# Quantised context mixing, LoRA-routed FFN, grouped cross-attention and expert-gated layer

A Trainium2 kernel in raw Bass, and a series of changes to it. Each change is traced through the code, then its result is given.

The kernel builds one in-order instruction list per engine with `op` and `dma`; each call queues its semaphore waits and then an instruction with one optional increment, and the token it returns is a semaphore name with a count. Float32 operands are split by `copy_hi` and `sub_lo` into a high and a low part, and `mm3` adds three products of those parts in a PSUM bank. The first stage makes K and V for two batches, stores them in DRAM scratch through `khl`, and interleaves layernorm, the quantised product and the routed FFN; the second runs 64 batch-head passes of attention, and the third runs the expert-gated layer. The stages reuse the same SBUF, since `two` and `three` are laid out one over the other. The dictionary `free` keeps, for each buffer or bank, the tokens that its next writer has to wait for.

## The inputs

The reference program's inputs, by name, type and shape:

~~~text
x: float32 [2, 512, 1024]
ctx_4096: float32 [2, 1024, 1024]
mask_BxSxS2_ff0: float32 [2, 512, 1024]
L0_xattn_x1_scale: float32 [1]
L0_xattn_x1_zp: float32 [1]
L0_xattn_x2_scale: float32 [1]
L0_xattn_x2_zp: float32 [1]
L0_ffn_W: float32 [1024, 1024]
L0_ffn_b: float32 [1024]
L0_ffn_A: float32 [8, 16, 1024]
L0_ffn_B: float32 [8, 1024, 16]
L0_ffn_router_W: float32 [8, 1024]
L0_ffn_router_b: float32 [8]
L1_xattn_wq: float32 [1024, 4096]
L1_xattn_wk: float32 [1024, 1024]
L1_xattn_wv: float32 [1024, 1024]
L1_xattn_wo: float32 [4096, 1024]
L1_ffn_W_up: float32 [1024, 1024]
L1_ffn_gate_w: float32 [4, 1024]
L1_ffn_expert_bias: float32 [4]
L1_ffn_lora_A: float32 [4, 8, 1024]
L1_ffn_lora_B: float32 [4, 1024, 8]
~~~

## The kernel

This version passes the check below. Parts that the changes do not touch are left out, as marked.

~~~python
from contextlib import ExitStack
import concourse.bass as bass
from concourse import mybir
F32 = mybir.dt.float32
F32R = mybir.dt.float32r
BF16 = mybir.dt.bfloat16
ALU = mybir.AluOpType
ACT = mybir.ActivationFunctionType
AX = mybir.AxisListType.X
MAGIC = 12582912.0
EPS = 1e-5
LOWEST = -3.4028234663852886e38
SP, PE, DV, AC, PO = "sync", "tensor", "vector", "scalar", "gpsimd"
class Queues:
    def __init__(self, nc, ctx):
        self.nc, self.ctx = nc, ctx
        self.q = {e: [] for e in (SP, PE, DV, AC, PO)}
        self.sems, self.count = {}, {}
    def op(self, eng, fn, w=(), s=None, inc=1):
        for name, value in w:
            self.q[eng].append((name, value, None))
        if s is None:
            self.q[eng].append((None, 0, fn))
            return None
        if s not in self.sems:
            self.sems[s] = self.ctx.enter_context(self.nc.semaphore(s))
            self.count[s] = 0
        self.count[s] += inc
        sem = self.sems[s]
        self.q[eng].append((None, 0, lambda e: fn(e).then_inc(sem, inc)))
        return (s, self.count[s])
    def dma(self, dst, src, w=(), s=None, eng=SP):
        return self.op(eng, lambda e: e.dma_start(dst, src), w, s, 16)
    def emit(self, eng, e):
# ... lines 35 to 41 left out
def fl(ap):
    return ap.rearrange("p a b -> p (a b)")
def f32(ap):
    return ap.bitcast(F32)
def build(nc, A, out):
    with ExitStack() as ctx:
        build_in(nc, ctx, A, out)
def build_in(nc, ctx, A, out):
    Q = Queues(nc, ctx)
    op, dma = Q.op, Q.dma
    def alloc(stack, name, shape, dt=F32):
        return stack.enter_context(nc.sbuf_tensor(name, shape, dt))
    ps = ctx.enter_context(nc.psum_tensor("ps", [128, 8, 512], F32))
    k_d = nc.dram_tensor("k_scratch", [16, 128, 2, 1024], F32, kind="Internal").ap()
    v_d = nc.dram_tensor("v_scratch", [16, 128, 2, 1024], F32, kind="Internal").ap()
    h_d = nc.dram_tensor("h_scratch", [2, 128, 8, 2, 512], F32, kind="Internal").ap()
    x2_d = nc.dram_tensor("x2_scratch", [8, 128, 1024], F32, kind="Internal").ap()
    x3_d = nc.dram_tensor("x3_scratch", [8, 128, 1024], F32, kind="Internal").ap()
    def bank(b):
        return ps[:, b, :]
    def pair(b):
        return fl(ps[:, b:b + 2, :])
    def copy_hi(dst, src, w, s):
        return op(AC, lambda e: e.copy(dst, src), w, s)
    def sub_lo(eng, dst, src, hi, w, s):
        return op(eng, lambda e: e.tensor_tensor(dst, src, f32(hi), ALU.subtract), w, s)
    def tt(dst, a, b, o, w, s, eng=DV):
        return op(eng, lambda e: e.tensor_tensor(dst, a, b, o), w, s)
    def tsc(dst, a, s1, s2, o1, o2, w, s):
        if o2 is None:
            return op(DV, lambda e: e.tensor_scalar(dst, a, s1, None, o1), w, s)
        return op(DV, lambda e: e.tensor_scalar(dst, a, s1, s2, o1, o2), w, s)
    def stt(dst, a, sc, b, o1, o2, w, s):
        return op(DV, lambda e: e.scalar_tensor_tensor(out=dst, in0=a, scalar=sc, in1=b, op0=o1, op1=o2), w, s)
    def mm(dst, l, r, start, stop, w=(), s=None):
        return op(PE, lambda e: e.matmul(dst, l, r, start=start, stop=stop), w, s)
    def mm3(dst, lh, ll, rh, rl, start, stop, w=(), s=None):
        mm(dst, ll, rh, start, False, w)
        mm(dst, lh, rl, False, False)
        return mm(dst, lh, rh, False, stop, (), s)
    def transpose(dst, src, ident, w=(), s=None):
        return op(PE, lambda e: e.transpose(dst, src, ident), w, s)
    identf = alloc(ctx, "identf", [128, 128])
# ... lines 85 to 87 left out
    ln_n = [0]
    def layernorm(x, dst, w, wdst, s):
        c = sm[:, ln_n[0] % 4, :]
        ln_n[0] += 1
# ... lines 92 to 101 left out
    def rope(src, cos, sin, u, t, w, wu, s):
        tt(u, src, cos, ALU.mult, w + wu, None)
        tt(t[0:64], src[64:128], sin[64:128], ALU.mult, (), None)
        return tt(t[64:128], src[0:64], sin[0:64], ALU.mult, (), s)
    NR = 3
# ... lines 107 to 133 left out
    one.close()
    two = ExitStack()
    hTa = alloc(two, "hTa", [128, 4, 2, 512], F32R)
    wqh = alloc(two, "wqh", [128, 3, 512], F32R)
    wql = alloc(two, "wql", [128, 3, 512], F32R)
    araw = alloc(two, "araw", [128, 4, 512])
    hTb = alloc(two, "hTb", [128, 4, 2, 512], F32R)
    ksb = alloc(two, "ksb", [128, 2, 2, 1024], F32R)
    mask = alloc(two, "mask", [128, 4, 1024])
    psb = alloc(two, "psb", [128, 3, 1024])
    qsb = alloc(two, "qsb", [128, 2, 2, 512], F32R)
    pth = alloc(two, "pth", [128, 8, 512], F32R)
    ptl = alloc(two, "ptl", [128, 8, 512], F32R)
    vsb = alloc(two, "vsb", [128, 2, 1024], F32R)
    cosq = alloc(two, "cosq", [128, 512])
    sinq = alloc(two, "sinq", [128, 512])
    osb = alloc(two, "osb", [128, 2, 2, 2, 512], F32R)
    woh = alloc(two, "woh", [128, 2, 2, 512], F32R)
    wol = alloc(two, "wol", [128, 2, 2, 512], F32R)
    ua = alloc(two, "ua", [128, 512])
    ta = alloc(two, "ta", [128, 512])
    rb = alloc(two, "rb", [128, 512])
    xa = alloc(two, "xa", [128, 4, 1024])
    st = alloc(two, "st", [128, 4, 16])
    two.close()
    three = ExitStack()
    upa = alloc(three, "upa", [128, 2, 2, 1024], F32R)
    upb = alloc(three, "upb", [128, 1, 2, 1024], F32R)
    ag_raw = alloc(three, "ag_raw", [128, 288])
    agh = alloc(three, "agh", [128, 8, 36], F32R)
    agl = alloc(three, "agl", [128, 8, 36], F32R)
    alloc(three, "pad0", [128, 160])
    raw3 = alloc(three, "raw3", [128, 2, 1024])
    upc = alloc(three, "upc", [128, 2, 2, 1024], F32R)
    upd = alloc(three, "upd", [128, 1, 2, 1024], F32R)
    h4 = alloc(three, "h4", [128, 2, 1024])
    x3 = alloc(three, "x3", [128, 3, 1024])
    lbr = alloc(three, "lbr", [128, 1024])
    h4h = alloc(three, "h4h", [128, 2, 8, 128], F32R)
    h4l = alloc(three, "h4l", [128, 2, 8, 128], F32R)
    alloc(three, "pad1", [128, 1024])
    upe = alloc(three, "upe", [128, 2, 2, 1024], F32R)
    lbh = alloc(three, "lbh", [128, 1024], F32R)
    lbl = alloc(three, "lbl", [128, 1024], F32R)
    y = alloc(three, "y", [128, 2, 1024])
    zs = alloc(three, "zs", [128, 2, 128])
    zth = alloc(three, "zth", [128, 2, 128], F32R)
    ztl = alloc(three, "ztl", [128, 2, 128], F32R)
    g_sb = alloc(three, "g_sb", [128, 2, 32])
    eb = alloc(three, "eb", [128, 8])
    three.close()
    def x_tile(i):
        return x_lo[:, i, :] if i < 4 else x_hi[:, i - 4, :]
    def slot(i, hl):
        s = i % 9
        if s == 6:
            return spare[:, hl, :]
        return slots[:, s if s < 6 else s - 1, hl, :]
    free = {}
    def fr(key):
        return list(free.get(key, []))
    n_raw = [0]
    def load_split(src, hi, lo, w, eng=PO):
        r = n_raw[0] % NR
        n_raw[0] += 1
        d = dma(raw[:, r, :], src, fr(("raw", r)), f"d_raw{r}")
        h = copy_hi(hi, raw[:, r, :], [d] + w, "a_hi")
        l = sub_lo(eng, lo, raw[:, r, :], hi, [h] + w, "p_lo" if eng == PO else "v_lo")
        free[("raw", r)] = [l]
        return [h, l]
    tok_c = {}
    def load_c(i, eng=PO):
        src = A["ctxT"][i // 8, i % 8] if i < 16 else A["W"][i - 16]
        tok_c[i] = load_split(src, slot(i, 0), slot(i, 1), fr(("c", i % 9)), eng)
    units = [(b, g, kind) for b in range(2) for g in range(8) for kind in "kv"]
    tok_w = {}
    def load_w(n, eng=PO):
        if n < 32:
            b, g, kind = units[n]
            src = A["wk" if kind == "k" else "wv"][g]
        else:
            src = A["loraA"] if n == 32 else A["loraB"]
        tok_w[n] = load_split(src, wh[:, n % 2, :], wl[:, n % 2, :], fr(("w", n % 2)), eng)
# ... lines 217 to 219 left out
    for k in range(1, 8):
        load_c(k, DV if k % 2 else PO)
    t_cos = [dma(cosk[:, :], A["cosk"], (), "d_cosk"), dma(sink[:, :], A["sink"], (), "d_sink")]
    t_id = dma(identf[:, :], A["identf"], (), "d_identf")
    t_idb = [dma(identb[:, :], A["identb"], (), "d_identb"), dma(onesb[:, :], A["onesb"], (), "d_onesb")]
    t_sc = dma(scal[:, 0:4], A["scal"], (), "d_scal")
# ... lines 226 to 234 left out
    kv_n = [0]
    tok_kd, tok_vd = {}, {}
    late = []
    def kv_products(group):
        banks = [(kv_n[0] + j) % 4 for j in range(len(group))]
        last = {}
        for k in range(8):
            for j, (n, half) in enumerate(group):
                b, bk = units[n][0], banks[j]
                c = b * 8 + k
                rh = slot(c, 0)[:, half * 512:half * 512 + 512]
                rl = slot(c, 1)[:, half * 512:half * 512 + 512]
                lh, ll = wh[:, n % 2, k * 128:k * 128 + 128], wl[:, n % 2, k * 128:k * 128 + 128]
                end = n % 16 == 15 and half == 1
                last[j] = mm3(bank(bk), lh, ll, rh, rl, k == 0, k == 7,
                              tok_w[n] + tok_c[c] + (fr(("b", bk)) if k == 0 else []),
                              "t_kv" if k == 7 or end else None)
                if end:
                    free[("c", c % 9)] = [last[j]]
        for j, (n, half) in enumerate(group):
            free[("w", n % 2)] = [last[j]]
        return [(n, half, banks[j], last[j]) for j, (n, half) in enumerate(group)]
    def kv_store(n, half, bk, t):
        b, g, kind = units[n]
        o = kv_n[0] % 2
        kv_n[0] += 1
        u = u_sb[:, o, :]
        if kind == "k":
            cs = slice(half * 512, half * 512 + 512)
            tr = rope(bank(bk), cosk[:, cs], sink[:, cs], u, t_sb[:, :], [t] + t_cos + fr("t"), fr(("u", o)), "v_kr")
            free[("b", bk)] = [tr]
            tu = tt(u, u, t_sb[:, :], ALU.add, [tr], "p_ku", eng=PO)
            free["t"] = [tu]
            th = copy_hi(khl[:, o, 0, :], u, [tu] + fr(("khl", o)), "a_khi")
            tl = sub_lo(PO, khl[:, o, 1, :], u, khl[:, o, 0, :], [th] + fr(("khl", o)), "p_klo")
            free[("u", o)] = [tl]
            td = dma(k_d[b * 8 + g, :, :, cs], f32(khl[:, o, :, :]), [th, tl], f"d_khl{o}")
            free[("khl", o)] = [td]
            tok_kd.setdefault(b * 8 + g, []).append(td)
            return
        tu = op(AC, lambda e: e.copy(u, bank(bk)), [t] + fr(("u", o)), "a_vt")
        free[("b", bk)] = [tu]
        def finish():
            for j in range(4):
                t2 = transpose(ps[:, 6, j * 128:j * 128 + 128], u[:, j * 128:j * 128 + 128], identf[:, :],
                               [tu, t_id] + fr(("b", 6)), "t_vtr" if j == 3 else None)
            free[("u", o)] = [t2]
            th = copy_hi(khl[:, o, 0, :], bank(6), [t2] + fr(("khl", o)), "a_khi")
            tl = sub_lo(DV, khl[:, o, 1, :], bank(6), khl[:, o, 0, :], [th] + fr(("khl", o)), "v_klo")
            free[("b", 6)] = [tl]
            td = dma(v_d[b * 8 + g, :, :, half * 512:half * 512 + 512], f32(khl[:, o, :, :]), [th, tl], f"d_khl{o}")
            free[("khl", o)] = [td]
            tok_vd.setdefault(b * 8 + g, []).append(td)
        late.append(finish)
    temps = [(tmp[:, k, :], []) for k in range(3)]
    def take():
        return temps.pop(0)
    def give(t, toks):
        temps.append((t, toks))
    R = small[:, 0:8]
    def quantise(q, src, rs, z, dst, w, wd, s):
        t = tsc(q, src, scal[:, rs:rs + 1], scal[:, z:z + 1], ALU.mult, ALU.add, w, "v_q")
        t2 = tsc(q, q, MAGIC, MAGIC, ALU.add, ALU.max, [t], "v_q")
        t3 = tsc(dst, q, MAGIC + 255.0, -(MAGIC + 128.0), ALU.min, ALU.add, [t2] + wd, s)
        return t, t3
    tok_a1T, tok_bq = [], {}
    n_a = [0]
    def background_x(b):
        pend = []
        for i in range(4):
            tile = b * 4 + i
            h, wh_ = take()
            th = layernorm(x_tile(tile), h, t_x[tile], wh_, "v_h")
            yield
            while pend:
                pend.pop(0)()
            a = n_a[0] % 2
            n_a[0] += 1
            av = a_sb[:, a, :]
            _, ta_ = quantise(h, h, 4, 1, av, [th, t_s], fr(("a", a)), "v_a")
            give(h, [ta_])
            t = op(AC, lambda e, av=av, tile=tile: e.activation(av, av, ACT.Copy, accum_out=R[:, tile:tile + 1]),
                   [ta_], "a_rs")
            tsc(R[:, tile:tile + 1], R[:, tile:tile + 1], scal[:, 7:8], None, ALU.mult, None, [t], "v_rs")
            def turn(i=i, a=a, t=t):
                pb = bank(7).bitcast(BF16)
                for k8 in range(8):
                    t2 = transpose(pb[:, k8 * 128:k8 * 128 + 128], a_sb[:, a, k8 * 128:k8 * 128 + 128], identb[:, :],
                                   [t] + t_idb + fr(("b", 7)), "t_atr" if k8 == 7 else None)
                free[("a", a)] = [t2]
                t2 = op(AC, lambda e: e.copy(a1T[:, :, i * 128:i * 128 + 128],
                                             pb.rearrange("p (k t) -> p k t", k=8)),
                        [t2] + fr("a1T"), "a_a1T")
                free[("b", 7)] = [t2]
                tok_a1T.append(t2)
            pend.append(turn)
            yield
        while pend:
            pend.pop(0)()
    def background_c(b):
        for k in range(8):
            r = n_raw[0] % NR
            n_raw[0] += 1
            d = dma(raw[:, r, :], A["ctx"][b, k], fr(("raw", r)), f"d_raw{r}")
            _, tq = quantise(raw[:, r, :], raw[:, r, :], 5, 3, bq[:, k, :], [d, t_s], fr("bq"), "v_bq")
            free[("raw", r)] = [tq]
            tok_bq[k] = tq
            yield
    def l0_product(b):
        w = list(tok_a1T) + list(tok_bq.values()) + t_idb
        for nh in range(2):
            for k in range(8):
                t = mm(bank(4 + nh), onesb[:, :], bq[:, k, nh * 512:nh * 512 + 512], k == 0, k == 7,
                       w + fr(("b", 4 + nh)), "t_l0" if k == 7 else None)
            t_c = tsc(ctab[:, nh * 512:nh * 512 + 512], bank(4 + nh), scal[:, 6:7], scal[:, 9:10], ALU.mult, ALU.add,
                      [t], "v_ctab")
            free[("b", 4 + nh)] = [t_c]
        for n in range(8):
            i, nh = n // 2, n % 2
            tile, bk = b * 4 + i, 4 + n % 2
            for k in range(8):
                t = mm(bank(bk), a1T[:, k, i * 128:i * 128 + 128], bq[:, k, nh * 512:nh * 512 + 512],
                       k == 0, k == 7, fr(("b", bk)), "t_l0" if k == 7 else None)
            q, wq_ = take()
            xs = x_tile(tile)[:, nh * 512:nh * 512 + 512]
            t2 = stt(q[:, 0:512], bank(bk), R[:, tile:tile + 1], ctab[:, nh * 512:nh * 512 + 512], ALU.add, ALU.add,
                     [t, t_c] + wq_, "v_l0")
            free[("b", bk)] = [t2]
            t3 = stt(xs, q[:, 0:512], scal[:, 8:9], xs, ALU.mult, ALU.add, [t2], "v_l0")
            give(q, [t3])
            t_x[tile] = [t3]
        free["bq"] = free["a1T"] = [t]
        tok_a1T.clear()
        free["ctab"] = [t2]
        return t
    def run_kv(ns, bx, bc=iter(())):
        ns = list(ns)
        if ns[0] % 16 == 0:
            groups = [[(ns[0], 0), (ns[0], 1), (ns[1], 0), (ns[1], 1)]]
            ns = ns[2:]
        else:
            groups = []
        groups += [[(n, half)] for n in ns for half in range(2)]
        for group in groups:
            if len(group) == 1 and group[0][1] == 0 and group[0][0] + 1 not in tok_w:
                load_w(group[0][0] + 1)
            done = kv_products(group)
            if len(group) > 1:
                load_w(group[-1][0] + 1, DV)
            while late:
                late.pop(0)()
            for u in done:
                kv_store(*u)
                next(bc if units[u[0]][2] == "k" else bx, None)
        for rest in (bc, bx):
            for _ in rest:
                pass
    def finish_late():
        while late:
            late.pop(0)()
    run_kv(range(0, 16), background_x(0), background_c(0))
    load_w(17)
    for k in range(8):
        load_c(8 + k)
    finish_late()
    l0_product(0)
    run_kv(range(16, 24), background_x(1), background_c(1))
    finish_late()
    t_l0 = l0_product(1)
    w_h2 = [t_l0]
    t_bias = dma(ctab[:, :], A["bias"], fr("ctab"), "d_bias")
    t_rt = [dma(small[:, 64:128], A["rw"], (), "d_rw"), dma(small[:, 40:56], A["rb"], (), "d_rb")]
    tok_h2, tok_ts = {}, {}
    def ffn_norm(tile):
        h, w = take()
        t = layernorm(x_tile(tile), h, t_x[tile], w, "v_h")
        t_x[tile] = [tt(x_tile(tile), x_tile(tile), ctab[:, :], ALU.add, [t, t_bias], "p_xb", eng=PO)]
        return h, t
    def tile_transposes(h, t):
        for j in range(8):
            t2 = transpose(ps[:, 4 + j // 4, (j % 4) * 128:(j % 4) * 128 + 128], h[:, j * 128:j * 128 + 128],
                           identf[:, :], [t, t_id] + (fr(("b", 4)) + fr(("b", 5)) if j == 0 else []),
                           "t_htr" if j == 7 else None)
        give(h, [t2])
        return t2
    def ffn_transposes(tile, h, t):
        i = tile % 4
        t2 = tile_transposes(h, t)
        dst = h2h[:, :, i * 128:i * 128 + 128]
        src = pair(4).rearrange("p (k t) -> p k t", k=8)
        w = w_h2 + fr(("h2", i))
        th = copy_hi(dst, src, [t2] + w, "a_h2")
        tl = sub_lo(DV, h2l[:, :, i * 128:i * 128 + 128], src, dst, [th] + w, "v_h2")
        free[("b", 4)] = free[("b", 5)] = [tl]
        tok_h2[i] = [th, tl]
    def router(b):
        w = [x for v in tok_h2.values() for x in v]
        op(DV, lambda e: e.tensor_reduce(small[:, 8:16], f32(h2h[:, :, 179:511]), AX, ALU.add), w)
        t = op(DV, lambda e: e.tensor_reduce(small[:, 16:24], f32(h2l[:, :, 179:511]), AX, ALU.add), (), "v_rt")
        t = tt(small[:, 8:16], small[:, 8:16], small[:, 16:24], ALU.add, [t], "v_rt")
        qbc, wq_ = take()
        t_q = op(DV, lambda e: e.tensor_copy(qbc.rearrange("p (k m) -> p k m", k=8),
                                             small[:, 8:16].unsqueeze(2).broadcast_to([128, 8, 128])),
                 [t] + wq_, "v_rt")
        def end():
            for k in range(8):
                t2 = mm(ps[:, 6, 0:8], qbc[:, k * 128:k * 128 + 128], small[:, 64 + k * 8:72 + k * 8], k == 0, k == 7,
                        [t_q] + t_rt + fr(("b", 6)), "t_rt" if k == 7 else None)
            give(qbc, [t2])
            t = stt(small[:, 16:24], ps[:, 6, 0:8], 1.0 / 332.0, small[:, 40:48], ALU.mult, ALU.add, [t2], "v_rt")
            free[("b", 6)] = [t]
            t = op(DV, lambda e: e.reduce_max(small[:, 32:33], small[:, 16:24], AX), [t], "v_rt")
            t = tsc(small[:, 33:34], small[:, 32:33], -1.0, None, ALU.mult, None, [t], "v_rt")
            t = op(AC, lambda e: e.activation(small[:, 24:32], small[:, 16:24], ACT.Exp, bias=small[:, 33:34],
                                              accum_out=small[:, 34:35]), [t], "a_rt")
            t = op(DV, lambda e: e.reciprocal(small[:, 35:36], small[:, 34:35]), [t], "v_rt")
            t = op(DV, lambda e: e.tensor_tensor_reduce(out=small[:, 56:64], in0=small[:, 24:32],
                                                        in1=small[:, 48:56], scale=2.0, scalar=0.0, op0=ALU.mult,
                                                        op1=ALU.add, accum_out=small[:, 36:37]), [t], "v_rt")
            return tsc(small[:, 37 + b:38 + b], small[:, 36:37], small[:, 35:36], None, ALU.mult, None, [t], "v_rt")
        return end
    held, tok_r = {}, {}
    def background_ffn():
        held[0] = ffn_norm(0)
        yield
        for i in range(1, 4):
            held[i] = ffn_norm(i)
            ffn_transposes(i - 1, *held[i - 1])
            yield
        ffn_transposes(3, *held[3])
        yield
        end = router(0)
        yield
        tok_r[0] = end()
        held[4] = ffn_norm(4)
        yield
        held[5] = ffn_norm(5)
        yield
    steps = background_ffn()
    run_kv(range(24, 31), steps, steps)
    load_w(32)
    load_c(16)
    for half in range(2):
        done = kv_products([(31, half)])
        finish_late()
        kv_store(*done[0])
    t_kv_end = done[0][3]
    temps.append((cosk[:, :], [("v_kr", Q.count["v_kr"])]))
    for i in range(17, 19):
        load_c(i)
    load_w(33)
    def lora_t(b):
        for k in range(8):
            t = mm3(bank(7), wh[:, 0, k * 128:k * 128 + 128], wl[:, 0, k * 128:k * 128 + 128], h2h[:, k, :],
                    h2l[:, k, :], k == 0, k == 7,
                    tok_w[32] + [x for v in tok_h2.values() for x in v] + (fr(("b", 7)) if k == 0 else []),
                    "t_lt" if k == 7 else None)
        return t
    def lora_scale(b, t):
        u = u_sb[:, 0, :]
        t2 = tsc(u, bank(7), small[:, 37 + b:38 + b], None, ALU.mult, None, [t, tok_r[b]] + fr(("u", 0)), "v_ts")
        free[("b", 7)] = [t2]
        w = fr("ts")
        th = copy_hi(ts_sb[:, 0, :], u, [t2] + w, "a_ts")
        tl = sub_lo(DV, ts_sb[:, 1, :], u, ts_sb[:, 0, :], [th] + w, "v_tl")
        free[("u", 0)] = [tl]
        tok_ts[b] = [th, tl]
    tok_x2, tok_hd = {}, {}
    def ffn_main(i, k, nh, bk):
        return mm3(bank(bk), h2h[:, k, i * 128:i * 128 + 128], h2l[:, k, i * 128:i * 128 + 128],
                   slot(16 + k, 0)[:, nh * 512:nh * 512 + 512], slot(16 + k, 1)[:, nh * 512:nh * 512 + 512],
                   k == 0, False, tok_c[16 + k] + tok_h2[i] + (fr(("b", bk)) if k == 0 else []),
                   "t_fm" if k == 7 else None)
    def ffn_half(i, nh, bk):
        for k in range(8):
            t = ffn_main(i, k, nh, bk)
        if nh:
            free[("h2", i)] = [t]
    def ffn_end(b, i, bks):
# ... lines 514 to 522 left out
        free["ts"] = [t]
        tok_x2[tile] = dma(x2_d[tile], x, [t2], f"d_x{tile}")
        h, w = take()
        t = layernorm(x, h, [t2], w, "v_h")
        held[("h3", tile)] = (h, t)
        return t
    def h3_out(tile):
        b, i = tile // 4, tile % 4
        t2 = tile_transposes(*held[("h3", tile)])
        for j in range(2):
            th = copy_hi(khl[:, j, 0, :], bank(4 + j), [t2] + fr(("khl", j)), "a_khi")
            tl = sub_lo(DV, khl[:, j, 1, :], bank(4 + j), khl[:, j, 0, :], [th], "v_klo")
            free[("b", 4 + j)] = [tl]
            for hl in range(2):
                td = dma(h_d[b, :, 4 * j:4 * j + 4, hl, i * 128:i * 128 + 128],
                         f32(khl[:, j, hl, :]).rearrange("p (k t) -> p k t", k=4), [tl, th], f"d_khl{j}")
            free[("khl", j)] = [td]
            tok_hd.setdefault(b, []).append(td)
    t = lora_t(0)
    finish_late()
    lora_scale(0, t)
    for i in range(19, 24):
        load_c(i)
    for k in range(8):
        for i in range(2):
            for nh in range(2):
                t = ffn_main(i, k, nh, 2 * i + nh)
    free[("h2", 0)] = free[("h2", 1)] = [t]
    ffn_end(0, 0, [0, 1])
    ffn_end(0, 1, [2, 3])
# ... lines 553 to 567 left out
    h3_out(3)
    ffn_transposes(7, *held[7])
    ffn_half(0, 1, 1)
    end_r = router(1)
    t_lt = lora_t(1)
    ffn_half(1, 0, 2)
    tok_r[1] = end_r()
    lora_scale(1, t_lt)
    edge_x = [tok_x2[i] for i in range(4)] + [t_n3]
    edge_raw = fr(("raw", 0)) + fr(("raw", 1)) + fr(("raw", 2))
    tok_wq, tok_wo, tok_q, tok_h3 = {}, {}, {}, {}
    n_ar = [0]
    for r in range(4):
        free[("ar", r)] = [t_kv_end]
    for r in range(3):
        free[("wq", r)] = edge_raw
    def load_split2(src, hi, lo, w):
        r = n_ar[0] % 4
        n_ar[0] += 1
        d = dma(araw[:, r, :], src, fr(("ar", r)), f"d_ar{r}")
        h = copy_hi(hi, araw[:, r, :], [d] + w, "a_whi")
        l = sub_lo(PO, lo, araw[:, r, :], hi, [h] + w, "p_wlo")
        free[("ar", r)] = [l]
        return [h, l]
    def load_wq(n):
        if n >= 128:
            return
        head, half = (n // 2) % 32, n % 2
        sl = n % 3
        tok_wq[n] = load_split2(A["wq"][head, :, half * 512:half * 512 + 512], wqh[:, sl, :], wql[:, sl, :],
                                fr(("wq", sl)))
    def hT(k, hl):
        return hTa[:, k, hl, :] if k < 4 else hTb[:, k - 4, hl, :]
    def load_h(b, w, wt):
        dst = hTa[:, 2 * w:2 * w + 2, :, :] if w < 2 else hTb[:, 2 * w - 4:2 * w - 2, :, :]
        tok_h3[(b, w)] = dma(f32(dst), h_d[b, :, 2 * w:2 * w + 2, :, :], tok_hd[b] + wt, f"d_h{w}")
# ... lines 604 to 634 left out
    def load_k(G):
        if G < 16:
            tok_k[G] = dma(f32(ksb[:, G % 2, :, :]), k_d[G], tok_kd[G] + fr(("k", G % 2)), f"d_k{G % 2}")
    def load_v(G):
        if G < 16:
            tok_v[G] = dma(f32(vsb[:, :, :]), v_d[G], tok_vd[G] + fr("v"), "d_v")
    def load_mask(b, i, w):
        tok_m[(b, i)] = dma(mask[:, i, :], A["mask"][b * 4 + i], w, f"d_m{i}")
    def q_part(H, k, bk=5):
        for k in (k, k + 1):
            n = 2 * H + k // 4
            sl = n % 3
            c = (k % 4) * 128
            t = mm3(bank(bk), wqh[:, sl, c:c + 128], wql[:, sl, c:c + 128], hT(k, 0), hT(k, 1),
                    k == 0, k == 7, tok_wq[n] + [tok_h3[(H // 32, k // 2)]] + (fr(("b", bk)) if k == 0 else []),
                    "t_q" if k % 2 else None)
        if k % 4 == 3:
            free[("wq", (2 * H + k // 4) % 3)] = [t]
        if H == 31:
            load_h(1, k // 2, [t])
        return t
    def q_end(H, t, bk=5):
        o = H % 2
        tr = rope(bank(bk), cosq[:, :], sinq[:, :], ua[:, :], ta[:, :], [t] + t_cq + fr("ta"), fr("ua"), "v_qr")
        free[("b", bk)] = [tr]
        tu = tt(ua[:, :], ua[:, :], ta[:, :], ALU.add, [tr], "p_qu", eng=PO)
        free["ta"] = [tu]
        w = fr(("q", o))
        th = copy_hi(qsb[:, o, 0, :], ua[:, :], [tu] + w, "a_qhi")
        tl = sub_lo(PO, qsb[:, o, 1, :], ua[:, :], qsb[:, o, 0, :], [th] + w, "p_qlo")
        free["ua"] = [tl]
        tok_q[H] = [th, tl]
    n_p = [0]
    tok_p, tok_pt = {}, {}
    def scores(H, i):
        b, G, o = H // 32, H // 4, H % 2
        for nh in range(2):
            t = mm3(bank(nh), qsb[:, o, 0, i * 128:i * 128 + 128], qsb[:, o, 1, i * 128:i * 128 + 128],
                    ksb[:, G % 2, 0, nh * 512:nh * 512 + 512], ksb[:, G % 2, 1, nh * 512:nh * 512 + 512], True, True,
                    tok_q[H] + [tok_k[G]] + fr("s_bank"), "t_s" if nh else None)
        if i == 3:
            free[("q", o)] = [t]
            if H % 4 == 3:
                free[("k", G % 2)] = [t]
        r = n_p[0] % 3
        n_p[0] += 1
        P = psb[:, r, :]
        c = st[:, H % 4, :]
        tm = op(DV, lambda e: e.tensor_tensor_reduce(out=P, in0=pair(0), in1=mask[:, i, :], scale=1.0,
                                                     scalar=LOWEST, op0=ALU.add, op1=ALU.max,
                                                     accum_out=c[:, i:i + 1]),
                [t, tok_m[(b, i)]] + fr(("p", r)), "v_max")
        free["s_bank"] = [tm]
        if H == 31:
            load_mask(1, i, [tm])
        tn = tsc(c[:, 4 + i:5 + i], c[:, i:i + 1], -1.0, None, ALU.mult, None, [tm], "v_nmax")
        te = op(AC, lambda e: e.activation(P, P, ACT.Exp, bias=c[:, 4 + i:5 + i], accum_out=c[:, 8 + i:9 + i]),
                [tn, tm], "a_exp")
        tok_p[(H, i)] = (r, te)
    turn_banks = [2, 3, 7]
    n_tb = [0]
    def next_turn_bank():
        bk = turn_banks[n_tb[0] % 3]
        n_tb[0] += 1
        return bk
    def p_turn(H, i, half):
        r, te = tok_p[(H, i)]
        bk = next_turn_bank()
        for k in range(4):
            c = (half * 4 + k) * 128
            t = transpose(ps[:, bk, k * 128:k * 128 + 128], psb[:, r, c:c + 128],
                          identf[:, :], [te] + fr(("tb", bk)), "t_p" if k == 3 else None)
        free[("p", r)] = [t]
        src = bank(bk).rearrange("p (k t) -> p k t", k=4)
        ks, qs = slice(half * 4, half * 4 + 4), slice(i * 128, i * 128 + 128)
        w = fr("pt")
        th = copy_hi(pth[:, ks, qs], src, [t] + w, "a_pt")
        tl = sub_lo(DV, ptl[:, ks, qs], src, pth[:, ks, qs], [th] + w, "v_pt")
        free[("tb", bk)] = [tl]
        tok_pt.setdefault(H, []).extend([th, tl])
    tok_rb = {}
    def inverse_rows(H):
        c = st[:, H % 4, :]
        t = op(DV, lambda e: e.reciprocal(c[:, 12:16], c[:, 8:12]), [tok_p[(H, 3)][1]], "v_rinv")
        bk = next_turn_bank()
        for i in range(4):
            t2 = transpose(ps[:, bk, i * 128:i * 128 + 128], c[:, 12 + i:13 + i].broadcast_to([128, 128]),
                           identf[:, :], [t] + fr(("tb", bk)), "t_rb" if i == 3 else None)
        t3 = op(AC, lambda e: e.copy(rb[:, :], bank(bk)), [t2] + fr("rb"), "a_rb")
        free[("tb", bk)] = [t3]
        tok_rb[H] = t3
    def values(H):
        w = tok_pt[H] + [tok_v[H // 4]] + fr("o_bank")
        for k in range(8):
            t = mm3(bank(4), vsb[:, 0, k * 128:k * 128 + 128], vsb[:, 1, k * 128:k * 128 + 128],
                    pth[:, k, :], ptl[:, k, :], k == 0, k == 7, w, "t_av" if k == 7 else None)
        free["pt"] = [t]
# ... lines 732 to 735 left out
    def o_out(H, t):
        t2 = tt(ta[:, :], bank(4), rb[:, :], ALU.mult, [t, tok_rb[H]] + fr("ta"), "v_o")
        free["o_bank"] = free["rb"] = [t2]
        j, i = (H // 2) % 2, H % 2
        w = fr(("o", j))
        th = copy_hi(osb[:, j, i, 0, :], ta[:, :], [t2] + w, "a_o")
        tl = sub_lo(DV, osb[:, j, i, 1, :], ta[:, :], osb[:, j, i, 0, :], [th] + w, "v_olo")
        free["ta"] = [tl]
        tok_o[H] = [th, tl]
    tok_x3 = {}
    def wo_part(q, i):
        j, nh = (q - 2) // 2, q % 2
        if q < 2 or j >= 32:
            return
        b = j // 16
        for hd in range(2):
            t = mm3(bank(6), osb[:, j % 2, hd, 0, i * 128:i * 128 + 128], osb[:, j % 2, hd, 1, i * 128:i * 128 + 128],
                    woh[:, nh, hd, :], wol[:, nh, hd, :], hd == 0, hd == 1,
                    tok_wo[q] + tok_o[2 * j] + tok_o[2 * j + 1] + (fr(("b", 6)) if hd == 0 else []),
                    "t_wo" if hd else None)
        if i == 3:
            free[("wo", nh)] = [t]
            if nh:
                free[("o", j % 2)] = [t]
        xs = xa[:, i, nh * 512:nh * 512 + 512]
        t = tt(xs, bank(6), xs, ALU.add, [t, tok_xa[(b, i)]], "v_xa")
        free[("b", 6)] = [t]
        if j % 16 == 15 and nh:
            tok_x3[b * 4 + i] = dma(x3_d[b * 4 + i], xa[:, i, :], [t], f"d_xs{i}")
            if b == 0:
                tok_xa[(1, i)] = dma(xa[:, i, :], x2_d[4 + i], [tok_x3[i], tok_x2[4 + i]], f"d_xa{i}")
    q_part(0, 0, 7)
    q_part(0, 2, 7)
    q_part(1, 0, 6)
    q_part(1, 2, 6)
    h3_out(7)
    edge += [("t_htr", Q.count["t_htr"]), ("v_klo", Q.count["v_klo"]), ("d_khl0", Q.count["d_khl0"]),
             ("d_khl1", Q.count["d_khl1"])]
    for key in [("k", 0), ("k", 1), "v", ("p", 0), ("p", 1), ("p", 2), "pt", ("q", 0), ("q", 1), ("o", 0), ("o", 1),
                ("wo", 0), ("wo", 1), "ua", "ta", "rb"]:
        free[key] = edge
    free[("tb", 2)], free[("tb", 3)] = fr(("b", 2)), fr(("b", 3))
    free["s_bank"] = fr(("b", 0)) + fr(("b", 1))
    free["o_bank"] = fr(("b", 4))
    load_h(0, 2, edge)
    load_wq(3)
    t_cq = [dma(cosq[:, :], A["cosq"], edge, "d_cosq"), dma(sinq[:, :], A["sinq"], edge, "d_sinq")]
    load_h(0, 3, edge)
    load_k(0)
    load_mask(0, 0, edge)
    load_mask(0, 1, edge)
# ... lines 787 to 789 left out
    for i in range(4):
        tok_xa[(0, i)] = dma(xa[:, i, :], x2_d[i], [tok_x2[i]] + edge, f"d_xa{i}")
    q_part(0, 4, 7)
    q_end(0, q_part(0, 6, 7), 7)
    q_part(1, 4, 6)
    t = q_part(1, 6, 6)
    load_wq(4)
    load_wq(5)
    q_end(1, t, 6)
    free[("tb", 7)] = fr(("b", 7))
    scores(0, 0)
    scores(0, 1)
    n3 = [0]
    tok_up, t_x3, tok_ag = {}, {}, []
    pend3 = {}
    def up(k, hl):
        t, j = [(upa, 0), (upa, 1), (upb, 0), (upc, 0), (upc, 1), (upd, 0), (upe, 0), (upe, 1)][k]
        return t[:, j, hl, :]
    def load_up(k, w):
        r = n3[0] % 2
        n3[0] += 1
        d = dma(raw3[:, r, :], A["up"][k], fr(("ar", 2 * r)) + fr(("ar", 2 * r + 1)), f"d_r3{r}")
        h = copy_hi(up(k, 0), raw3[:, r, :], [d] + w, "a_up")
        l = sub_lo(PO, up(k, 1), raw3[:, r, :], up(k, 0), [h] + w, "p_up")
        free[("ar", 2 * r)] = free[("ar", 2 * r + 1)] = [l]
        tok_up[k] = [h, l]
    def load_x3(i, w=()):
        sl = i % 3
        t_x3[i] = dma(x3[:, sl, :], x3_d[i], [tok_x3[i]] + list(w) + fr(("x3", sl)), f"d_x3{sl}")
    tok_h4, tok_z, tok_zt, tok_n = {}, {}, {}, {}
    def norm3(i):
        tok_n[i] = layernorm(x3[:, i % 3, :], h4[:, i % 2, :], [t_x3[i]], fr(("h4", i % 2)), "v_h4")
    def trans3(i):
        sl = i % 2
        for j in range(8):
            t2 = transpose(ps[:, 2 + j // 4, (j % 4) * 128:(j % 4) * 128 + 128], h4[:, sl, j * 128:j * 128 + 128],
                           identf[:, :], [tok_n[i]] + fr(("tb", 2)) + fr(("tb", 3)), "t_h4" if j == 7 else None)
        free[("h4", sl)] = [t2]
        src = pair(2).rearrange("p (k t) -> p k t", k=8)
        w = fr(("h4t", sl))
        th = copy_hi(h4h[:, sl, :, :], src, [t2] + w, "a_h4")
        tl = sub_lo(DV, h4l[:, sl, :, :], src, h4h[:, sl, :, :], [th] + w, "v_h4l")
        free[("tb", 2)] = free[("tb", 3)] = [tl]
        tok_h4[i] = [th, tl]
    def gate(i):
        sl = i % 2
        for k in range(8):
            t = mm3(ps[:, 7, 0:36], h4h[:, sl, k, :], h4l[:, sl, k, :], agh[:, k, :], agl[:, k, :], k == 0, k == 7,
                    tok_h4[i] + tok_ag + fr(("tb", 7)), "t_g" if k == 7 else None)
        g = g_sb[:, sl, :]
        t = tt(g[:, 0:4], ps[:, 7, 32:36], eb[:, 0:4], ALU.add, [t, t_eb] + fr(("g", sl)), "v_g")
        t = op(DV, lambda e: e.reduce_max(g[:, 4:5], g[:, 0:4], AX), [t], "v_g")
        t = tsc(g[:, 8:12], g[:, 0:4], g[:, 4:5], None, ALU.is_equal, None, [t], "v_g")
        t = op(DV, lambda e: e.tensor_tensor_scan(g[:, 12:16], eb[:, 4:8], g[:, 8:12], 0.0, ALU.mult, ALU.add),
               [t], "v_g")
        t = stt(g[:, 16:20], g[:, 12:16], 1.0, g[:, 8:12], ALU.is_equal, ALU.mult, [t], "v_g")
        t = tt(zs[:, sl, 0:32].rearrange("p (e r) -> p e r", e=4), ps[:, 7, 0:32].rearrange("p (e r) -> p e r", e=4),
               g[:, 16:20].unsqueeze(2).broadcast_to([128, 4, 8]), ALU.mult, [t, t_zz] + fr(("zs", sl)), "v_z")
        free[("tb", 7)] = [t]
        free[("g", sl)] = [t]
        tok_z[i] = t
# ... lines 851 to 885 left out
    for p in range(66):
        if p % 4 == 0:
            load_k(p // 4 + 1)
        if 1 <= p and p + 2 < 64:
            load_wq(2 * (p + 2) + 2) if p > 0 else None
        elif p == 0:
            load_wq(6)
        load_wo(p + 1)
        if 1 <= p <= 64:
            o_out(p - 1, values(p - 1))
            if (p - 1) % 4 == 3:
                load_v((p - 1) // 4 + 1)
        for w in range(4):
            if p < 64:
                p_turn(p, w, 0)
            if w == 3 and p < 64:
                inverse_rows(p)
            if p < 64:
                if p + 2 < 64:
                    tq = q_part(p + 2, 2 * w)
                p_turn(p, w, 1)
                if w == 1 and p + 2 < 64:
                    load_wq(2 * (p + 2) + 3)
            if p == 65 and w in (0, 2):
                trans3(w // 2)
            if p == 65 and w in (1, 3):
                gate(w // 2)
            wo_part(p, w)
            if w < 2:
                if p < 64:
                    scores(p, w + 2)
            elif p + 1 < 64:
                scores(p + 1, w - 2)
        if p + 2 < 64:
            q_end(p + 2, tq)
        before_three(p)
    for bk in (0, 1, 4, 5):
        free[("b", bk)] = fr("s_bank") + fr("o_bank") + fr(("b", 5))
    def z_turn(i):
        sl = i % 2
        t = transpose(ps[:, 6, 0:128], zs[:, sl, :], identf[:, :], [tok_z[i]] + fr(("b", 6)), "t_z")
        free[("zs", sl)] = [t]
        w = fr(("zt", sl))
        th = copy_hi(zth[:, sl, :], ps[:, 6, 0:128], [t] + w, "a_z")
        tl = sub_lo(DV, ztl[:, sl, :], ps[:, 6, 0:128], zth[:, sl, :], [th] + w, "v_zl")
        free[("b", 6)] = [tl]
        tok_zt[i] = [th, tl]
    def main3(i, k, nh, bk):
        sl = i % 2
        mm3(bank(bk), h4h[:, sl, k, :], h4l[:, sl, k, :], up(k, 0)[:, nh * 512:nh * 512 + 512],
            up(k, 1)[:, nh * 512:nh * 512 + 512], k == 0, False,
            tok_up[k] + tok_h4[i] + (fr(("b", bk)) if k == 0 else []))
# ... lines 938 to 970 left out
    def _(e):
        Q.emit(SP, e)
    @block.tensor
    def _(e):
        Q.emit(PE, e)
    @block.vector
    def _(e):
        Q.emit(DV, e)
    @block.scalar
    def _(e):
        Q.emit(AC, e)
    @block.gpsimd
    def _(e):
        Q.emit(PO, e)
def kernel(**inp):
# ... lines 986 to 989 left out
    def c(a):
        return np.ascontiguousarray(a)
    f = {k: np.asarray(v) for k, v in inp.items()}
    ctx = f["ctx_4096"]
    def slices(w, n):
        return c(w.reshape(8, 128, n, 128).transpose(2, 1, 0, 3).reshape(n, 128, 1024))
    def rows(w, m):
        return c(w.reshape(8, 128, m).transpose(1, 0, 2).reshape(128, 8 * m))
# ... lines 998 to 1010 left out
    rb = np.concatenate([np.tile(f["L0_ffn_router_b"][None, :], (128, 1)), onehot], 1)
    eb = np.concatenate([np.tile(f["L1_ffn_expert_bias"][None, :], (128, 1)), np.ones((128, 4), np.float32)], 1)
    arrays = {
# ... lines 1014 to 1020 left out
        "scal": np.tile(scal[None, :], (128, 1)),
# ... lines 1022 to 1025 left out
        "bias": np.tile(f["L0_ffn_b"][None, :], (128, 1)),
# ... lines 1027 to 1036 left out
    aps = {k[3:]: nc.dram_tensor(k, v.shape, mybir.dt.from_np(v.dtype), kind="ExternalInput").ap()
           for k, v in arrays.items()}
    o = nc.dram_tensor("out_0", (8, 128, 1024), F32, kind="ExternalOutput").ap()
# ... lines 1040 to 1043 left out
~~~

## The check

Each version is built for the chip and then run in the instruction-level simulator with its race detector on. The run must end, and the outputs must be finite and agree with the reference within bounds. A version can fail by a data race (a PSUM bank conflict among them), a semaphore race, a deadlock, NaN or inf, wrong values, a read of memory that it has not written, or a refusal by the build. The simulator fills memory that was never written with NaN and refuses most reads of bytes that still belong to an earlier tile.

## Change 1, to the kernel above

~~~diff
--- before.py
+++ after.py
@@ -140,13 +140,13 @@
     hTb = alloc(two, "hTb", [128, 4, 2, 512], F32R)
     ksb = alloc(two, "ksb", [128, 2, 2, 1024], F32R)
     mask = alloc(two, "mask", [128, 4, 1024])
+    cosq = alloc(two, "cosq", [128, 512])
+    sinq = alloc(two, "sinq", [128, 512])
     psb = alloc(two, "psb", [128, 3, 1024])
     qsb = alloc(two, "qsb", [128, 2, 2, 512], F32R)
     pth = alloc(two, "pth", [128, 8, 512], F32R)
     ptl = alloc(two, "ptl", [128, 8, 512], F32R)
     vsb = alloc(two, "vsb", [128, 2, 1024], F32R)
-    cosq = alloc(two, "cosq", [128, 512])
-    sinq = alloc(two, "sinq", [128, 512])
     osb = alloc(two, "osb", [128, 2, 2, 2, 512], F32R)
     woh = alloc(two, "woh", [128, 2, 2, 512], F32R)
     wol = alloc(two, "wol", [128, 2, 2, 512], F32R)
@@ -171,7 +171,7 @@
     lbr = alloc(three, "lbr", [128, 1024])
     h4h = alloc(three, "h4h", [128, 2, 8, 128], F32R)
     h4l = alloc(three, "h4l", [128, 2, 8, 128], F32R)
-    alloc(three, "pad1", [128, 1024])
+    alloc(three, "pad1", [128, 2048])
     upe = alloc(three, "upe", [128, 2, 2, 1024], F32R)
     lbh = alloc(three, "lbh", [128, 1024], F32R)
     lbl = alloc(three, "lbl", [128, 1024], F32R)
~~~

The change allocates `cosq` and `sinq` before `psb` instead of after `vsb`, and widens `pad1` from 1024 to 2048 columns. Two things are to be checked: whether the last reads of `cosq`, `sinq` and `psb` are ordered before `trans3` writes `h4h` and `h4l`, and whether `upe`, `lbh`, `lbl`, `y` and `zs` are written only after the buffers beneath them are last used.

Counted in fp32 columns from the stage's start, `mask` ends at 21504. `cosq` now takes 21504–22015, `sinq` 22016–22527, `psb` 22528–25599 and `qsb` 25600–27647. `h4h` and `h4l` take 21504–25599, so they lie on the first three. Their writes `a_h4` and `v_h4l` follow `t_h4`. On PE the transposes that raise `t_h4` stand behind `p_turn(63, 3, 1)`, the last reader of `psb`, and behind `scores(63, 0)`, which waits for `tok_q[63]` and through `p_qu` for the last `v_qr`. Matmuls complete in program order (the Trainium skill, "TensorE: Matmul & The Clock Gate"), so all three buffers are finished with.

`cosq` plus `sinq` move `pth`, `ptl` and `vsb` up by 1024, and `pad1` moves `upe` and its followers by 1024. `upe` covers exactly `pth`; `lbh`, `lbl` and `y` fill `ptl`'s 31744–35839; `zs` starts on `vsb` at 35840. No pairing and no wait changes.

On entry, `t_cq` and the keys for `psb`, `qsb`, `pth`, `ptl` and `vsb` all carry `edge`, so exchanging their places exposes none of them.

Verdict: it passes the check.

Result: the version passed the check.

## Change 2, to the kernel above

~~~diff
--- before.py
+++ after.py
@@ -796,7 +796,6 @@
     load_wq(4)
     load_wq(5)
     q_end(1, t, 6)
-    free[("tb", 7)] = fr(("b", 7))
     scores(0, 0)
     scores(0, 1)
     n3 = [0]
~~~

The change removes the assignment of `free[("tb", 7)]` from `fr(("b", 7))` that stood before `scores(0, 0)`. Two things are to be checked: whether the `rope` reads of bank 7 in `q_end(0, ...)` are ordered before the first `p_turn` write to that bank, and whether every later user of bank 7, `gate` included, waits for the bank's last reader.

`rope` in `q_end(0, ...)` reads bank 7 in three VectorE multiplies, and the third raises `v_qr`; the queue is strict FIFO (the Trainium skill, "PSUM — Partial Sum Buffer"). `p_qu` waits for `v_qr`, `a_qhi` for `p_qu`, and `a_qhi` with `p_qlo` forms `tok_q[0]`. `scores(0, 0)` puts waits for `tok_q[0]` on PE's queue. `turn_banks` is `[2, 3, 7]`, so bank 7 is next written by the third turn, `p_turn(0, 1, 0)`, later on that queue. `fr(("tb", 7))` is empty there, yet PE has already passed the `tok_q[0]` waits, so the three reads have ended.

Each `p_turn` stores `[tl]`, and `tl` waits for `th`, so it covers both reads of the bank. A head takes nine turns, eight of `p_turn` and one of `inverse_rows`, so every head starts again at bank 2. Bank 7 then serves `p_turn(H, 1, 0)`, `p_turn(H, 2, 1)` and `p_turn(H, 3, 1)`, each but the first of head 0 waiting for the `v_pt` of that bank's turn before it. `gate(0)` waits for the `v_pt` of head 63 and stores `v_z`, the last of a chain that begins with the read of columns 32 to 35. Every later use finds its token.

Verdict: it passes the check.

Result: the version passed the check.

## Change 3, to the kernel above

~~~diff
--- before.py
+++ after.py
@@ -192,14 +192,13 @@
     free = {}
     def fr(key):
         return list(free.get(key, []))
-    n_raw = [0]
+    raws = [(r, []) for r in range(NR)]
     def load_split(src, hi, lo, w, eng=PO):
-        r = n_raw[0] % NR
-        n_raw[0] += 1
-        d = dma(raw[:, r, :], src, fr(("raw", r)), f"d_raw{r}")
+        r, wr = raws.pop(0)
+        d = dma(raw[:, r, :], src, wr, f"d_raw{r}")
         h = copy_hi(hi, raw[:, r, :], [d] + w, "a_hi")
         l = sub_lo(eng, lo, raw[:, r, :], hi, [h] + w, "p_lo" if eng == PO else "v_lo")
-        free[("raw", r)] = [l]
+        raws.append((r, [l]))
         return [h, l]
     tok_c = {}
     def load_c(i, eng=PO):
@@ -254,6 +253,16 @@
         for j, (n, half) in enumerate(group):
             free[("w", n % 2)] = [last[j]]
         return [(n, half, banks[j], last[j]) for j, (n, half) in enumerate(group)]
+    stores = []
+    def store(dst, o, w, toks):
+        def issue():
+            td = dma(dst, f32(khl[:, o, :, :]), w, f"d_khl{o}")
+            free[("khl", o)] = [td]
+            toks.append(td)
+        stores.append(issue)
+    def issue_stores():
+        while stores:
+            stores.pop(0)()
     def kv_store(n, half, bk, t):
         b, g, kind = units[n]
         o = kv_n[0] % 2
@@ -268,9 +277,7 @@
             th = copy_hi(khl[:, o, 0, :], u, [tu] + fr(("khl", o)), "a_khi")
             tl = sub_lo(PO, khl[:, o, 1, :], u, khl[:, o, 0, :], [th] + fr(("khl", o)), "p_klo")
             free[("u", o)] = [tl]
-            td = dma(k_d[b * 8 + g, :, :, cs], f32(khl[:, o, :, :]), [th, tl], f"d_khl{o}")
-            free[("khl", o)] = [td]
-            tok_kd.setdefault(b * 8 + g, []).append(td)
+            store(k_d[b * 8 + g, :, :, cs], o, [th, tl], tok_kd.setdefault(b * 8 + g, []))
             return
         tu = op(AC, lambda e: e.copy(u, bank(bk)), [t] + fr(("u", o)), "a_vt")
         free[("b", bk)] = [tu]
@@ -282,9 +289,7 @@
             th = copy_hi(khl[:, o, 0, :], bank(6), [t2] + fr(("khl", o)), "a_khi")
             tl = sub_lo(DV, khl[:, o, 1, :], bank(6), khl[:, o, 0, :], [th] + fr(("khl", o)), "v_klo")
             free[("b", 6)] = [tl]
-            td = dma(v_d[b * 8 + g, :, :, half * 512:half * 512 + 512], f32(khl[:, o, :, :]), [th, tl], f"d_khl{o}")
-            free[("khl", o)] = [td]
-            tok_vd.setdefault(b * 8 + g, []).append(td)
+            store(v_d[b * 8 + g, :, :, half * 512:half * 512 + 512], o, [th, tl], tok_vd.setdefault(b * 8 + g, []))
         late.append(finish)
     temps = [(tmp[:, k, :], []) for k in range(3)]
     def take():
@@ -332,12 +337,17 @@
         while pend:
             pend.pop(0)()
     def background_c(b):
+        def load(k):
+            r, wr = raws.pop(0)
+            return r, dma(raw[:, r, :], A["ctx"][b, k], wr, f"d_raw{r}")
+        ahead = load(0)
+        yield
         for k in range(8):
-            r = n_raw[0] % NR
-            n_raw[0] += 1
-            d = dma(raw[:, r, :], A["ctx"][b, k], fr(("raw", r)), f"d_raw{r}")
+            r, d = ahead
+            if k < 7:
+                ahead = load(k + 1)
             _, tq = quantise(raw[:, r, :], raw[:, r, :], 5, 3, bq[:, k, :], [d, t_s], fr("bq"), "v_bq")
-            free[("raw", r)] = [tq]
+            raws.append((r, [tq]))
             tok_bq[k] = tq
             yield
     def l0_product(b):
@@ -367,6 +377,9 @@
         tok_a1T.clear()
         free["ctab"] = [t2]
         return t
+    def finish_late():
+        while late:
+            late.pop(0)()
     def run_kv(ns, bx, bc=iter(())):
         ns = list(ns)
         if ns[0] % 16 == 0:
@@ -378,20 +391,21 @@
         for group in groups:
             if len(group) == 1 and group[0][1] == 0 and group[0][0] + 1 not in tok_w:
                 load_w(group[0][0] + 1)
+            issue_stores()
             done = kv_products(group)
             if len(group) > 1:
                 load_w(group[-1][0] + 1, DV)
             while late:
                 late.pop(0)()
             for u in done:
+                if len(done) > 1:
+                    finish_late()
+                    issue_stores()
                 kv_store(*u)
                 next(bc if units[u[0]][2] == "k" else bx, None)
         for rest in (bc, bx):
             for _ in rest:
                 pass
-    def finish_late():
-        while late:
-            late.pop(0)()
     run_kv(range(0, 16), background_x(0), background_c(0))
     load_w(17)
     for k in range(8):
@@ -475,6 +489,7 @@
     load_w(32)
     load_c(16)
     for half in range(2):
+        issue_stores()
         done = kv_products([(31, half)])
         finish_late()
         kv_store(*done[0])
@@ -539,7 +554,9 @@
             free[("khl", j)] = [td]
             tok_hd.setdefault(b, []).append(td)
     t = lora_t(0)
+    issue_stores()
     finish_late()
+    issue_stores()
     lora_scale(0, t)
     for i in range(19, 24):
         load_c(i)
@@ -574,7 +591,7 @@
     tok_r[1] = end_r()
     lora_scale(1, t_lt)
     edge_x = [tok_x2[i] for i in range(4)] + [t_n3]
-    edge_raw = fr(("raw", 0)) + fr(("raw", 1)) + fr(("raw", 2))
+    edge_raw = [t for _, w in raws for t in w]
     tok_wq, tok_wo, tok_q, tok_h3 = {}, {}, {}, {}
     n_ar = [0]
     for r in range(4):
~~~

The change hands out `raw` slots from a list, loads `background_c` tiles one step ahead, and queues the `khl` stores for `issue_stores` to issue later. Two things are to be checked: whether each queued store is issued before `fr(("khl", o))` is read for that slot's next write, and whether `raws` holds a slot with its last reader's token at every pop.

`kv_n` alternates slot `o`. A one-unit group runs `issue_stores()`, then the previous v unit's `finish` on the other slot, then its own `kv_store`. It queues at most one store per slot, and the next group's `issue_stores()` sets `free[("khl", o)]` before that slot's turn comes again. In a group of four, `finish_late()` and `issue_stores()` run before each `kv_store`: unit 0's store is issued before unit 2's `finish` takes slot 0, and unit 1's before unit 3's `finish` takes slot 1. After `(31, 1)` the code issues, finishes and issues again before `h3_out` reads `fr(("khl", j))`. No slot is rewritten on an old token.

`raws` starts with three slots. `load_split` pops one and appends it with `l`, which waits for `h`, so both readers are covered. `background_c` holds one slot across a `yield` and two while loading ahead, so the list never falls below one; it returns `r` with `tq`, the last of three chained operations. `run_kv` exhausts `bc`, so `edge_raw` sees all three slots. Every wait names an operation emitted earlier, so the delayed stores close no circle.

Verdict: it passes the check.

Result: the version passed the check.

## Change 4, to the kernel above

~~~diff
--- before.py
+++ after.py
@@ -386,9 +386,6 @@
             for u in done:
                 kv_store(*u)
                 next(bc if units[u[0]][2] == "k" else bx, None)
-        for rest in (bc, bx):
-            for _ in rest:
-                pass
     def finish_late():
         while late:
             late.pop(0)()
@@ -438,11 +435,11 @@
                  [t] + wq_, "v_rt")
         def end():
             for k in range(8):
-                t2 = mm(ps[:, 6, 0:8], qbc[:, k * 128:k * 128 + 128], small[:, 64 + k * 8:72 + k * 8], k == 0, k == 7,
-                        [t_q] + t_rt + fr(("b", 6)), "t_rt" if k == 7 else None)
+                t2 = mm(ps[:, 7, 0:8], qbc[:, k * 128:k * 128 + 128], small[:, 64 + k * 8:72 + k * 8], k == 0, k == 7,
+                        [t_q] + t_rt + fr(("b", 7)), "t_rt" if k == 7 else None)
             give(qbc, [t2])
-            t = stt(small[:, 16:24], ps[:, 6, 0:8], 1.0 / 332.0, small[:, 40:48], ALU.mult, ALU.add, [t2], "v_rt")
-            free[("b", 6)] = [t]
+            t = stt(small[:, 16:24], ps[:, 7, 0:8], 1.0 / 332.0, small[:, 40:48], ALU.mult, ALU.add, [t2], "v_rt")
+            free[("b", 7)] = [t]
             t = op(DV, lambda e: e.reduce_max(small[:, 32:33], small[:, 16:24], AX), [t], "v_rt")
             t = tsc(small[:, 33:34], small[:, 32:33], -1.0, None, ALU.mult, None, [t], "v_rt")
             t = op(AC, lambda e: e.activation(small[:, 24:32], small[:, 16:24], ACT.Exp, bias=small[:, 33:34],
~~~

The change removes the loop that exhausts `bc` and `bx` at the end of `run_kv`, and moves the router product from bank 6 to bank 7. Two things are to be checked: whether every `turn` of `background_x` has run before `l0_product` reads `a1T`, and whether the `lora_t(1)` result in bank 7 is intact when `lora_scale(1, t_lt)` reads it.

`background_x` yields twice per tile, so eight `next` calls stop at the second `yield` of `i == 3`, with that tile's `turn` still in `pend`. `run_kv(range(16, 24), ...)` has four v units of two halves and makes exactly eight calls on `bx`. With the loop gone the last `turn` never runs, and `l0_product(1)` reads `a1T[:, :, 384:512]` as batch 0 left it. The fourth tile of batch 1 is built from the wrong activations.

`lora_t(1)` fills bank 7 with one column per token of batch 1. `end_r()` comes next, and its matmuls now write `ps[:, 7, 0:8]`. Their `fr(("b", 7))` cannot name a read of this product, because `lora_scale(1, t_lt)` is emitted afterwards. `k == 0` starts a group that overwrites columns 0 to 7; the other 504 keep their data. `lora_scale` waits for `tok_r[1]`, so it reads those eight columns as raw router sums over 332 tokens.

Neither fault breaks an order or an open group, so the run ends and both reach the output comparison together. Tokens 0 to 7 of batch 1 carry a false LoRA term, and the values are wrong.

Verdict: it gives wrong values.

Result: the version gave wrong values.

~~~text
output 0 (2, 512, 1024): relative error 5.013e-01 (under 2e-2 is asked for); farthest at (1, 7, 917): 215.82388305664062 for -20.516393661499023
~~~

## Change 5, to the kernel above

~~~diff
--- before.py
+++ after.py
@@ -903,17 +903,23 @@
             if p < 64:
                 if p + 2 < 64:
                     tq = q_part(p + 2, 2 * w)
-                p_turn(p, w, 1)
+                if w < 3:
+                    p_turn(p, w, 1)
                 if w == 1 and p + 2 < 64:
                     load_wq(2 * (p + 2) + 3)
             if p == 65 and w in (0, 2):
                 trans3(w // 2)
             if p == 65 and w in (1, 3):
                 gate(w // 2)
-            wo_part(p, w)
+            if w:
+                wo_part(p, w)
+            if w == 3 and p < 64:
+                inverse_rows(p)
             if w < 2:
                 if p < 64:
                     scores(p, w + 2)
+                if w == 0:
+                    wo_part(p, w)
             elif p + 1 < 64:
                 scores(p + 1, w - 2)
         if p + 2 < 64:
~~~

The change limits `p_turn(p, w, 1)` to `w < 3`, adds an `inverse_rows(p)` call after `wo_part` at `w == 3`, and places `wo_part(p, 0)` after `scores(p, 2)`. Two things are to be checked: whether every block of `pth` and `ptl` that `values(p)` reads is written for that head, and whether every `rb` write is ordered against the `o_out` reads.

`values(p)` multiplies all 512 columns of `pth[:, k, :]` and `ptl[:, k, :]` for `k` 0 to 7. Blocks 4 to 7 of columns 384–511 come from `p_turn(p, 3, 1)`, which `w < 3` drops. They are not written for the head. This is a fault, but `values(0)` is issued only in trip `p` = 1.

The old `inverse_rows(p)` remains, so each head calls it twice. Both `a_rb` copies wait for `fr("rb")`, set by the preceding `o_out` or, for head 0, by `edge`, and `o_out(p)` waits for the second copy through `tok_rb`. The `rb` writes are ordered against `o_out`.

Each call also writes `st`. In trip 0, between the two calls, `q_part` is on PE and `wo_part` returns at `q < 2`, so VectorE receives two adjacent `reciprocal` operations into `c[:, 12:16]`. Both wait only for tile 3's `a_exp`; the second does not wait for the first's `v_rinv`. No semaphore orders these writes, which is a data race. PE needs the second `v_rinv` before it reaches `values(0)`, so this comes first. Both compute the same four reciprocals, so this pair alone would leave a chip's `st` unharmed.

Verdict: it fails with a data race.

Result: the version failed with a data race.

~~~text
RaceCondition: Single-core race (core 0)
WRITE(st) without proper synchronization with prior op WRITE(st) which is DVE instruction #568, but this WRITE is only synchronized with DVE instructions through #566.
Prior Instruction I-17335 : DVE Reciprocal wait:S[a_exp]>=4 out=[dt.float32@st_set+12:[[64, 128], [1, 4]]] in=[dt.float32@st_set+8:[[64, 128], [1, 4]]]  update:S[v_rinv]++1
Current Instruction I-17336 : DVE Reciprocal out=[dt.float32@st_set+12:[[64, 128], [1, 4]]] in=[dt.float32@st_set+8:[[64, 128], [1, 4]]]  update:S[v_rinv]++1
~~~

## Change 6, on top of change 3

~~~diff
--- before.py
+++ after.py
@@ -398,9 +398,6 @@
             while late:
                 late.pop(0)()
             for u in done:
-                if len(done) > 1:
-                    finish_late()
-                    issue_stores()
                 kv_store(*u)
                 next(bc if units[u[0]][2] == "k" else bx, None)
         for rest in (bc, bx):
@@ -729,14 +726,16 @@
         tl = sub_lo(DV, ptl[:, ks, qs], src, pth[:, ks, qs], [th] + w, "v_pt")
         free[("tb", bk)] = [tl]
         tok_pt.setdefault(H, []).extend([th, tl])
-    tok_rb = {}
+    tok_rb, tok_ri = {}, {}
+    def inverse(H):
+        c = st[:, H % 4, :]
+        tok_ri[H] = op(DV, lambda e: e.reciprocal(c[:, 12:16], c[:, 8:12]), [tok_p[(H, 3)][1]], "v_rinv")
     def inverse_rows(H):
         c = st[:, H % 4, :]
-        t = op(DV, lambda e: e.reciprocal(c[:, 12:16], c[:, 8:12]), [tok_p[(H, 3)][1]], "v_rinv")
         bk = next_turn_bank()
         for i in range(4):
             t2 = transpose(ps[:, bk, i * 128:i * 128 + 128], c[:, 12 + i:13 + i].broadcast_to([128, 128]),
-                           identf[:, :], [t] + fr(("tb", bk)), "t_rb" if i == 3 else None)
+                           identf[:, :], [tok_ri[H]] + fr(("tb", bk)), "t_rb" if i == 3 else None)
         t3 = op(AC, lambda e: e.copy(rb[:, :], bank(bk)), [t2] + fr("rb"), "a_rb")
         free[("tb", bk)] = [t3]
         tok_rb[H] = t3
@@ -913,10 +912,10 @@
             if (p - 1) % 4 == 3:
                 load_v((p - 1) // 4 + 1)
         for w in range(4):
+            if w == 3 and p < 64:
+                inverse(p)
             if p < 64:
                 p_turn(p, w, 0)
-            if w == 3 and p < 64:
-                inverse_rows(p)
             if p < 64:
                 if p + 2 < 64:
                     tq = q_part(p + 2, 2 * w)
@@ -928,6 +927,8 @@
             if p == 65 and w in (1, 3):
                 gate(w // 2)
             wo_part(p, w)
+            if w == 3 and p < 64:
+                inverse_rows(p)
             if w < 2:
                 if p < 64:
                     scores(p, w + 2)
~~~

The change drops the `finish_late()` and `issue_stores()` calls between a group's `kv_store` calls, moves the reciprocal into `inverse`, and calls `inverse_rows` after `wo_part`. Two things are to be checked: whether each queued store reads its `khl` slot before a later `kv_store` overwrites it, and whether `inverse` runs after the `a_exp` sums of all four tiles are in `st`.

The first group has four units, k, k, v, v, on slots 0, 1, 0, 1. Its two k stores stay queued and its two `finish` calls wait in `late`. The next group's `issue_stores()` issues the k stores, so `free[("khl", 0)]` holds `d_khl0` at 16. Then both `finish` calls run; the first refills slot 0 and queues a store that will raise `d_khl0` to 32. `kv_store` for unit `(2, 0)` follows on slot 0 with no `issue_stores()` between. Its `copy_hi` waits for the third `p_ku` and for `fr(("khl", 0))`, still 16.

The v store enters SP's queue only at the following group, waiting for its own `a_khi` and `v_klo`. Nothing keeps ScalarE's write of `khl[:, 0, 0, :]` behind that store's read.

`inverse(p)` waits for `tok_p[(p, 3)]`, made by `scores(p, 3)` at `w == 1`. Tiles 0 to 3 raise `a_exp` in that order from ScalarE's strict FIFO queue, so all four sums are in `st` and this place holds. The failure is the data race on `khl`: on a chip too, `v_d` can receive K's data.

Verdict: it fails with a data race.

Result: the version failed with a data race.

~~~text
RaceCondition: Single-core race (core 0)
WRITE(khl) without proper synchronization with prior op READ(khl) that updates d_khl0 to 32, but this WRITE only waited on d_khl0 >= 16. The prior op is SDMA packets on HWDGE queue of SP (qSPDynamicHW) engines 0,1,2,3,4,5,6,7,8,9,10,11,12,13,14,15 (#31 on engine 0).
Prior Instruction I-101 :  SP DMACopy wait:S[v_klo]>=1 out=[dt.float32@v_scratch_set:[[1024, 256], [1, 1], [1, 512]]] in=[dt.float32@khl_set:[[2048, 128], [512, 2], [1, 512]]] queue=qSPDynamicHW mode=Copy oob_is_err=True cce_op=AluOpType.bypass single_packet=False ant_dge_precooked=False  update:S[d_khl0]+=16
Current Instruction I-21386 : ACT TensorCopy wait:S[p_ku]>=3 out=[dt.float32r@khl_set:[[2048, 128], [1, 512]]] in=[dt.float32@u_sb_set:[[1024, 128], [1, 512]]]  update:S[a_khi]++1
~~~
